# A change to a kernel

A Trainium2 kernel in raw Bass. Each change is traced through the code before it is run; then its result is given, and at the end why.

## The inputs

From the reference program:

~~~python
kernel_name = 'mk_xattn_seq_d4_seqx_r8_3917e2'
~~~

The reference program's inputs, by name, type and shape:

~~~text
x: float32 [2, 512, 128]
ctx_512: float32 [2, 77, 64]
mask_BxSxS_ik0: int32 [2, 512, 512]
mask_Bx1xS2_if1: int32 [2, 1, 77]
L0_xattn_Wq: float32 [128, 128]
L0_xattn_bq: float32 [128]
L0_xattn_Wk: float32 [64, 128]
L0_xattn_bk: float32 [128]
L0_xattn_Wv: float32 [64, 128]
L0_xattn_bv: float32 [128]
L0_xattn_gamma: float32 [128]
L0_xattn_beta: float32 [128]
L1_xattn_Wq: float32 [128, 128]
L1_xattn_bq: float32 [128]
L1_xattn_Wk: float32 [64, 128]
L1_xattn_bk: float32 [128]
L1_xattn_Wv: float32 [64, 128]
L1_xattn_bv: float32 [128]
L1_xattn_Wo: float32 [128, 128]
L1_xattn_bo: float32 [128]
L2_xattn_norm_g: float32 [128]
L2_xattn_norm_b: float32 [128]
L2_xattn_sa_kv: float32 [6, 128, 2048]
L2_xattn_sa_q: float32 [6, 128, 1024]
L2_xattn_sa_ow: float32 [6, 1024, 128]
L2_xattn_sa_ob: float32 [6, 128]
L2_xattn_ca_kv: float32 [6, 64, 2048]
L2_xattn_ca_q: float32 [6, 128, 1024]
L2_xattn_ca_ow: float32 [6, 1024, 128]
L2_xattn_ca_ob: float32 [6, 128]
L2_xattn_ff_w1: float32 [6, 128, 512]
L2_xattn_ff_b1: float32 [6, 512]
L2_xattn_ff_w2: float32 [6, 512, 128]
L2_xattn_ff_b2: float32 [6, 128]
L2_xattn_pre_g: float32 [6, 128]
L2_xattn_pre_b: float32 [6, 128]
L3_xattn_Wq: float32 [128, 128]
L3_xattn_bq: float32 [128]
L3_xattn_Wk: float32 [64, 128]
L3_xattn_bk: float32 [128]
L3_xattn_Wv: float32 [64, 128]
L3_xattn_bv: float32 [128]
L3_xattn_gamma: float32 [128]
L3_xattn_beta: float32 [128]
~~~

## The kernel

This version passes the check below. Parts that the changes do not touch are left out, as marked.

~~~python
from contextlib import ExitStack
import concourse.bass as bass
from concourse import mybir
F32 = mybir.dt.float32
I32 = mybir.dt.int32
ALU = mybir.AluOpType
ACT = mybir.ActivationFunctionType
AX = mybir.AxisListType.X
B, T, E = 2, 512, 128
M, CD = 77, 64
L, H, D, FF = 6, 16, 64, 512
P = 128
NT = B * T // P
TB = T // P
NPAIR = H * D // P
NF = FF // P
KEYS = T - P
BIG = 1.0e30
EPS_LATENT, EPS_DEC = 1e-6, 1e-5
STEPS = 3
SLOTS = 5
LEAD = 4
BM = B * M
WIDTH = 6
XHEADS = (6, 6, 4)
TRIPLE = [0, P, 3 * M]
def cross_starts(heads):
    cuts = [c + 3 * M * i for i in range(heads // 3) for c in TRIPLE[:2]]
    if heads % 3:
        cuts.append(heads // 3 * 3 * M)
    return cuts + [heads * M]
XBLK = [len(cross_starts(h)) - 1 for h in XHEADS]
NBLK = sum(XBLK)
assert XBLK == [4, 4, 3]
def block_heads(blk):
    pair = sorted((blk // 2 * 3 + blk % 2, min(blk // 2 * 3 + blk % 2 + 1, H - 1)))
    if pair[0] == pair[1]:
        return pair[0] - 1, pair[0]
    return tuple(sorted(pair, key=lambda h: h % 2))
def key_column(h):
    return h // 3 * 2 * P + h % 3 * M
def value_runs(i):
    runs, left = [], list(range(WIDTH * i, min(WIDTH * i + WIDTH, H)))
    while left:
        h = left.pop(0)
        if h + 2 in left and key_column(h + 2) == key_column(h) + BM:
            left.remove(h + 2)
            runs.append((h, 2))
        else:
            runs.append((h, 1))
    return runs
def cross_runs(r):
    runs, left = [], list(range(NBLK))
    while left:
        run = [left.pop(0)]
        while run[-1] + 4 in left and block_heads(run[-1] + 4)[r] == block_heads(run[-1])[r] + 6:
            run.append(run[-1] + 4)
            left.remove(run[-1])
        runs.append((run[0], len(run)))
    return runs
CROSS_RUNS = [cross_runs(r) for r in range(2)]
N_CAOW = sum(len(runs) for runs in CROSS_RUNS)
class Ring:
    def __init__(self, name, order, banks):
        self.name, self.banks = name, banks
        self.index = {e: i for i, e in enumerate(order)}
        self.total = [len(range(k, len(order), banks)) for k in range(banks)]
        assert len(self.index) == len(order)
    def bank(self, event):
        return self.index[event] % self.banks
    def count(self, event):
        return self.index[event] // self.banks + 1
    def full(self, event):
        return f"{self.name}_full{self.bank(event)}"
    def free(self, event):
        return f"{self.name}_free{self.bank(event)}"
    def value(self, event, l):
        return l * self.total[self.bank(event)] + self.count(event)
class Group:
    def __init__(self, cross, wide, j, b, index, of, phase):
        self.cross, self.wide, self.j, self.b, self.index, self.phase = cross, wide, j, b, index, phase
        self.heads = XHEADS[index] if cross else 1 if wide else TB
        self.head0 = sum(XHEADS[:index]) if cross else index * self.heads
        self.keys = M if cross else T if wide else P
        self.columns = self.heads * self.keys
        self.starts = cross_starts(self.heads) if cross else [k * P for k in range(TB + 1)]
        self.blocks = len(self.starts) - 1
        self.block0 = sum(XBLK[:index]) if cross else 0
        self.first, self.last = index == 0, index == of - 1
        self.g_slot = index % 4 if wide else b * TB + index
        self.v_slot = 4 + index % 4 if wide else b * TB + index
WEIGHTS = [("tq", i) for i in range(2)] + [("cq", i) for i in range(2)] + [(kind, i) for i in range(3) for kind in ("ck", "cv")] \
    + [("cG", i, r) for i in range(3) for r in range(2)]
LAG = {"out": 3}
FILL = 3
CV0_AT = (13, 17, 18, 24, 25, 26)
CV_AT = (4, 4, 4, 22, 23, 25)
# ... lines 98 to 100 left out
WEIGHTS_AT = (24, 23, 31, 32, 33, 33, 35, 35, 37, 37, 40, 40, 42, 42, 45, 44)
# ... lines 102 to 105 left out
LAST_AT = (8, 10, 12, 13, 17, 18)
FEED0 = ((8, 8, 9, 9), 10, (13, 14, 15, 15))
FEED1 = ((9, 8, 9, 9), 10, (15, 18, 19, 21))
class Unit:
    def __init__(self, name, wide, layers):
        self.name, self.wide, self.layers = name, wide, layers
        enter = 48 if wide else 8
# ... lines 113 to 132 left out
        self.early = [[] for _ in range(self.ticks)]
        self.jobs = [[] for _ in range(self.ticks)]
        self.norm = [[] for _ in range(self.ticks)]
        self.evict_o = [[] for _ in range(self.ticks)]
        self.attend = [[] for _ in range(self.ticks)]
        for g, group in enumerate(self.groups):
            for blk in range(group.blocks):
# ... lines 140 to 143 left out
                self.attend[at].append((g, blk))
        {"fast": self.place, "wide": self.place_wide, "end": self.place_end}[name]()
        self.tick_of_job = {e: t for t in range(self.ticks) for e in self.early[t] + self.jobs[t]}
        self.ring = Ring(name, [e for t in range(self.ticks) for e in self.early[t] + self.jobs[t]], 3)
        self.norms = [e for t in range(self.ticks) for e, step in self.norm[t] if step == STEPS - 1]
        self.score_at, self.exp_at, self.sum_at = ([[] for _ in range(self.ticks)] for _ in range(3))
        last = 0
        for n in range(self.chunks):
            group = self.groups[n // TB]
            made = ("G", group.j, group.b, group.index)
            if group.cross:
                made = ("cG", group.j, group.index, 1)
            elif not wide:
                made = ("G", group.j, group.b, group.index // 2, 1)
            ready = self.tick_of_job[made] + 2 if made in self.tick_of_job else 0
# ... lines 159 to 165 left out
    def normalise(self, at, event, by_step):
        for step in range(STEPS):
            self.norm[at + by_step[step]].append((event, step))
    def after_attention(self, j, b, cross, at, steps=(2, 3, 4, 5, 6, 7)):
        assert steps[1] + LAG.get("fin", 1) <= steps[2] <= steps[3] <= steps[4]
        self.evict_o[at + steps[0]].append(4 * j + 2 * cross + b)
        self.jobs[at + steps[1]].append(("fin", j, b, cross))
        self.normalise(at, ("xn", j, b, 1 + cross), steps[2:5])
        self.early[at + steps[5]].append(("xn", j, b, 1 + cross))
    def feed_forward(self, j, b, at, hidden, out, norm):
        for f in range(NF):
            self.jobs[at + hidden[f]].append(("h", j, b, f))
        self.jobs[at + out].append(("out", j, b))
        if j + 1 < self.layers:
            assert out + LAG["out"] <= norm[0] <= norm[1] <= norm[2]
            self.normalise(at, ("xn", j + 1, b, 0), norm[0:3])
            self.early[at + norm[3]].append(("xn", j + 1, b, 0))
    def self_operands(self, j, b, at, when):
        for i in range(2):
            kv, keys, values = when[3 * i:3 * i + 3]
            self.jobs[at + kv] += [("k", j, b, i), ("v", j, b, i)]
            self.jobs[at + keys] += [("G", j, b, i, 0), ("G", j, b, i, 1)]
            self.jobs[at + values] += [("V", j, b, i, 0), ("V", j, b, i, 1)]
    def last_attention(self, b, at, steps):
        turned, scores, exps, scaled, values, norm = steps
        self.jobs[at + turned].append(("x3", self.layers, b))
        self.jobs[at + scores].append(("s3", self.layers, b))
        self.late[at + exps].append(("exp3", b))
        self.late[at + scaled].append(("scale3", b))
        self.jobs[at + values].append(("p3", self.layers, b))
        assert values < norm
        self.normalise(at + norm, ("z", self.layers, b, 3), (0, 0, 0))
    def last_operands(self, at):
        for i, what in enumerate(("k3", "v3", "g3")):
            self.jobs[at[i]].append((what, self.layers, 0))
    def place_end(self):
        self.last_operands((0, 1, 3))
        for b in range(B):
            self.last_attention(b, 2 + b, (1, 4, 7, 8, 10, 12))
    def place(self):
        for b in range(B):
            self.early[1 + 4 * b].append(("xn", 0, b, 0))
        first = [[(kind, 0, i) for kind in ("ck", "cv")] for i in range(3)] + [[("cG", 0, i, r) for r in range(2)] for i in range(3)]
        for events, dt in zip(first, WEIGHTS0_AT, strict=True):
            self.jobs[1 + dt] += events
        self.jobs[8].append(("small", 0))
        self.self_operands(0, 0, 1, (0, 2, 3, 4, 6, 7))
        for j in range(self.layers):
            s0, s1, x0, x1 = (self.start[j, k] for k in range(4))
            after = self.end[j, 3]
            for i, dt in enumerate(CV_AT if j > 0 else CV0_AT):
                self.jobs[s0 + dt].append(("cV", j, i // 3, i % 3))
            self.self_operands(j, 1, s0, SELF1_AT)
            self.after_attention(j, 0, 0, s1, AFTER_S0)
            self.after_attention(j, 1, 0, x0, AFTER_S1)
            if j + 1 < self.layers:
                for (kind, *i), dt in zip(WEIGHTS, WEIGHTS_AT, strict=True):
                    self.jobs[s1 + dt].append((kind, j + 1, *i))
                self.self_operands(j + 1, 0, x1, SELF0_AT)
            self.after_attention(j, 0, 1, x1, AFTER_X0)
            self.feed_forward(j, 0, x1, *FEED0)
# ... lines 227 to 232 left out
    def place_wide(self):
# ... lines 234 to 236 left out
        for t, (kind, *i) in enumerate(WEIGHTS):
            self.jobs[t].append((kind, 0, *i))
        for i in range(6):
            self.jobs[len(WEIGHTS) + i].append(("cV", 0, i // 3, i % 3))
        for b in range(B):
            for p in range(NPAIR):
                at = self.start[0, b] + 8 * p - 13
                self.jobs[at].append(("k", 0, b, p))
                self.jobs[at + 1].append(("v", 0, b, p))
                for i in range(2):
                    self.jobs[at + 2 + i].append(("G", 0, b, 2 * p + i))
                    self.jobs[at + 5 + 4 * i].append(("V", 0, b, 2 * p + i))
        self.after_attention(0, 0, 0, self.start[0, 1])
        self.after_attention(0, 1, 0, self.start[0, 2])
        self.after_attention(0, 0, 1, self.start[0, 3])
        self.feed_forward(0, 0, self.start[0, 3], (8, 8, 9, 9), 10, ())
        self.after_attention(0, 1, 1, self.end[0, 3])
        self.feed_forward(0, 1, self.end[0, 3], (8, 8, 9, 9), 10, ())
FAST = Unit("fast", False, L)
WIDE = Unit("wide", True, 1)
END = Unit("end", False, 0)
PRE_CQ = [("cq", 0, i) for i in range(2)]
PRE_TQ = [("tq", 0, i) for i in range(2)]
PRE = Ring("pre", PRE_CQ + PRE_TQ, 3)
SQUARES = 4
ON_VECTOR = {"v", "V", "ck", "cv", "cV", "fin", "out", "v3", "s3", "p3"}
def by_vector(ring, event):
    return event[0] in ON_VECTOR and event[:2] != ("ck", 0)
def turned_by_vector(unit, n):
    return unit.groups[n // TB].cross or n % 2 == 1
N_SMALL = 6 * 16
SMALL_ROWS = L * (4 + NF)
def build(nc, a, out):
    with ExitStack() as ctx:
        def sb(name, shape, dt=F32):
            return ctx.enter_context(nc.sbuf_tensor(name, shape, dt))
        sems = {}
        def sem(name):
            if name not in sems:
                sems[name] = ctx.enter_context(nc.semaphore(name))
            return sems[name]
        def loaded(s, name):
            return (sem("L3_in"), 8 * 16) if s == "L3" else (sem(f"{s}_{name}_in"), 16)
        ident = sb("ident", [P, P])
        ones = sb("ones", [P, 1])
        X = sb("X", [P, NT, E])
        XN = sb("XN", [P, NT, E])
        ctx_in = XN[:, 0:2, :].rearrange("p b (d c) -> p b d c", d=2)
        XT = sb("XT", [P, B * T])
# ... lines 286 to 300 left out
        GV = sb("GV", [P, 16, T])
        G, V = GV[:, 0:8, :], GV[:, 8:16, :].rearrange("p s (t e) -> p s t e", t=TB)
# ... lines 303 to 306 left out
        PT = sb("PT", [P, 2, TB, T])
# ... lines 308 to 315 left out
        w1, w2 = sb("w1", [P, FF]), sb("w2", [P, NF, E])
        small = sb("small", [P, L, 4 + NF])
        b2 = sb("b2", [P, L, E])
        norm_g, norm_b = sb("norm_g", [P, 1]), sb("norm_b", [P, 1])
        OUTER = ["L0", "L1"]
# ... lines 321 to 343 left out
        OP = sb("OP", [P, B, T])
# ... lines 345 to 350 left out
        def bank(name):
            return ctx.enter_context(nc.psum_tensor(name, [P, T], F32))
# ... lines 353 to 356 left out
        def bank_of(ring, event):
            return W_ps[ring.bank(event)]
        def tiles(ap):
            return ap.rearrange("p (t e) -> p t e", e=P)
        def row(v):
            return v.rearrange("(a n) -> a n", a=1).broadcast_to([P, v.shape[0]])
        def by_key(ap, group):
            return ap[:, 0:group.columns].rearrange("p (h k) -> p h k", k=group.keys)
        def col(v):
            return v.rearrange("(p a) -> p a", a=1)
        def half(h):
            return slice(h % 2 * D, h % 2 * D + D)
        block = ctx.enter_context(nc.Block())
        @block.sync
        def _(sp):
            def layer(name, l):
                v = a["L2_xattn_" + name]
                v = v[bass.ds(l, 1)]
                return v.rearrange("a p n -> p (a n)") if len(v.shape) == 3 else v
            def heads(name, l):
                return a["L2_xattn_" + name][bass.ds(l, 1)].rearrange("a (g p) n -> p (a g) n", p=P)
            def load_q(l):
                sp.dma_start(saq[:], layer("sa_q", l)).then_inc(sem("saq_in"), 16)
            def load_kv(l):
                sp.dma_start(sakv[:], layer("sa_kv", l)).then_inc(sem("sakv_in"), 16)
            def load_o(l):
                sp.dma_start(saow[:], heads("sa_ow", l)).then_inc(sem("saow_in"), 16)
            def load_cross_q(l):
                sp.dma_start(caq[:], layer("ca_q", l)).then_inc(sem("caq_in"), 16)
            def load_cross_kv(l):
                for h in range(2):
                    sp.dma_start(cakv[half(h), :], layer("ca_kv", l)[:, h * H * D:(h + 1) * H * D])\
                      .then_inc(sem("cakv_in"), 16)
            def load_cross_o(l):
                v = a["L2_xattn_ca_ow"][bass.ds(l, 1)].rearrange("a (h d) n -> d (a h) n", d=D)
                for r in range(2):
                    for blk, n in CROSS_RUNS[r]:
                        h = block_heads(blk)[r]
                        sp.dma_start(caow[half(r), blk:blk + 4 * n - 3:4, :], v[:, h:h + 6 * n - 5:6, :])\
                          .then_inc(sem("caow_in"), 16)
            def load_ff(l):
                sp.dma_start(w1[:], layer("ff_w1", l)).then_inc(sem("ff_in"), 16)
                sp.dma_start(w2[:], heads("ff_w2", l)).then_inc(sem("ff_in"), 16)
            def load(s, *names):
                w = f"{s}_xattn_"
                place = {"Wq": wq[s], "Wk": wk[s], "Wv": wv[s], "bq": bq[s], "bk": bk[s]}
                for name in names:
                    v = a[w + name]
                    sp.dma_start(place[name][:], col(v) if name in ("bq", "bk") else v).then_inc(loaded(s, name)[0], 16)
            def load_rows(s, dst, name):
                sp.dma_start(dst[:], row(a[f"{s}_xattn_{name}"])).then_inc(loaded(s, name)[0], 16)
            def load_col(s, dst, name):
                sp.dma_start(dst[:], col(a[f"{s}_xattn_{name}"])).then_inc(sem(f"{s}_{name}_col_in"), 16)
            def load_small(l, n):
                names = ("sa_ob", "ca_ob", "pre_g", "pre_b")
                for c, name in enumerate(names):
                    v = a["L2_xattn_" + name][bass.ds(l, n)]
                    sp.dma_start(small[:, 0:n, c], v.rearrange("l p -> p l"), allow_slow_non_contiguous=True)\
                      .then_inc(sem("small_in"), 16)
                v = a["L2_xattn_ff_b1"][bass.ds(l, n)]
                for f in range(NF):
                    sp.dma_start(small[:, 0:n, 4 + f], v[:, f * P:(f + 1) * P].rearrange("l p -> p l"),
                                 allow_slow_non_contiguous=True).then_inc(sem("small_in"), 16)
                v = a["L2_xattn_ff_b2"][bass.ds(l, n)].rearrange("(a l) p -> a l p", a=1)
                sp.dma_start(b2[:, 0:n, :], v.broadcast_to([P, n, E])).then_inc(sem("small_in"), 16)
            def load_small_rows():
                for c, name in enumerate(("sa_ob", "ca_ob", "pre_g", "pre_b")):
                    sp.dma_start(small_rows[c * L:c * L + L, :], a["L2_xattn_" + name][0:L]).then_inc(sem("small_in"), 16)
                sp.dma_start(small_rows[4 * L:, :], a["L2_xattn_ff_b1"][0:L].rearrange("l (f p) -> (l f) p", p=P))\
                  .then_inc(sem("small_in"), 16)
                sp.dma_start(b2[:], a["L2_xattn_ff_b2"][0:L].rearrange("(a l) p -> a l p", a=1).broadcast_to([P, L, E]))\
                  .then_inc(sem("small_in"), 16)
            for d in range(2):
                sp.dma_start(ctx_in[0:M, :, d, :], a["ctx_512"].rearrange("b m c -> m b c")).then_inc(sem("ctx_in"), 16)
            load("L0", "Wk", "bk", "Wq", "bq", "Wv")
            load_rows("L0", bv["L0"], "bv")
            load("L1", "Wk", "bk", "Wq", "bq", "Wv")
            load_col("L0", gam_col, "gamma")
            load_col("L0", bet_col, "beta")
            load_col("L1", bv_col, "bv")
            sp.dma_start(wo1[:], a["L1_xattn_Wo"]).then_inc(sem("L1_Wo_in"), 16)
            load_rows("L0", bet["L0"], "beta")
            load_rows("L1", bo1, "bo")
            load_rows("L0", gam["L0"], "gamma")
            load_cross_q(0)
            load_q(0)
            load_kv(0)
            load_cross_kv(0)
            sp.dma_start(norm_g[:], col(a["L2_xattn_norm_g"])).then_inc(sem("norm_in"), 16)
            sp.dma_start(norm_b[:], col(a["L2_xattn_norm_b"])).then_inc(sem("norm_in"), 16)
            load_o(0)
            sp.dma_start(cross_bias[:].bitcast(I32), a["mask_Bx1xS2_if1"].rearrange("b a m -> a b m").broadcast_to([P, B, M]))\
              .then_inc(sem("cross_mask_in"), 16)
            load_small_rows()
            def emptied(unit, event, l):
                sp.wait_ge(sem(unit.ring.free(event)), unit.ring.value(event, l))
            sp.wait_ge(sem("L1_done"), 1)
            load_cross_o(0)
            load_ff(0)
            sp.wait_ge(sem("X_biased"), B)
            load("L3", "Wk", "Wq", "bk", "bq", "Wv")
            load_rows("L3", bv["L3"], "bv")
            load_rows("L3", gam["L3"], "gamma")
            load_rows("L3", bet["L3"], "beta")
            sp.wait_ge(sem("flag"), 1)
            general = sp.value_load(flag[0:1, 0:1], min_val=0, max_val=1)
            with sp.If(general < 1):
                for j in range(L):
                    if j > 0:
                        emptied(FAST, ("out", j - 1, 1), 0)
                        load_ff(j)
                    if j + 1 < L:
                        for event in (("cq", j, 1), ("cv", j, 2), ("tq", j, 1), ("ck", j, 2)):
                            if event in FAST.ring.index:
                                emptied(FAST, event, 0)
                            else:
                                sp.wait_ge(sem(PRE.free(event)), PRE.value(event, 0))
                        load_q(j + 1)
                        load_cross_q(j + 1)
# ... lines 476 to 502 left out
        def _(gp):
            nc.gpsimd.memset(ident[:], 0.0).then_inc(sem("gp_zero"), 1)
            gp.wait_ge(sem("gp_zero"), 1)
            nc.gpsimd.affine_select(out=ident[:], in_=ident[:], compare_op=ALU.not_equal, fill=1.0, base=0,
                                    pattern=[[-1, P]], channel_multiplier=1).then_inc(sem("consts"), 1)
# ... lines 508 to 510 left out
            def root(name, ts, count):
                gp.wait_ge(sem(name + "_var"), count)
                nc.gpsimd.tensor_tensor(rstd[:, ts], veps[:, ts], minus_half[:, ts], ALU.pow)\
                  .then_inc(sem(name + "_rstd"), 1)
            gp.wait_ge(sem("late_mask_in"), 16)
            nc.gpsimd.tensor_scalar(late_bias[:], full_bias[:, :, KEYS:T].bitcast(I32), 0, BIG, ALU.is_equal, ALU.mult)\
              .then_inc(sem("late_bias"), 1)
            gp.wait_ge(sem("L1_bq_in"), 16)
            nc.gpsimd.tensor_copy(bq_wide[:], bq["L1"][:].broadcast_to([P, P])).then_inc(sem("bq_wide"), 1)
            gp.wait_ge(sem("minus_half"), 1)
            root("L0", slice(0, TB), 1)
            root("L0", slice(TB, NT), 2)
            gp.wait_ge(sem("L0_beta_in"), 16)
            gp.wait_ge(sem("L1_bo_in"), 16)
            nc.gpsimd.tensor_tensor(bo1[:], bo1[:], bet["L0"][:], ALU.add).then_inc(sem("bo_beta"), 1)
            gp.wait_ge(sem("L0_gamma_in"), 16)
            gp.wait_ge(sem("bo_beta"), 1)
            gp.wait_ge(sem("L0_norm"), B)
            for b in range(B):
                rows = X[:, b * TB:(b + 1) * TB, :]
                nc.gpsimd.tensor_tensor(rows, XN[:, b * TB:(b + 1) * TB, :],
                                        gam["L0"][:].unsqueeze(1).broadcast_to([P, TB, E]), ALU.mult)\
                  .then_inc(sem("X_scaled"), 1)
                gp.wait_ge(sem("X_scaled"), b + 1)
                nc.gpsimd.tensor_tensor(rows, rows, bo1[:].unsqueeze(1).broadcast_to([P, TB, E]), ALU.add)\
                  .then_inc(sem("X_biased"), 1)
            for b in range(B):
                root("first", slice(b * TB, (b + 1) * TB), b + 1)
            def decoder(unit, l):
                for t in range(unit.ticks):
                    for n in unit.sum_at[t]:
                        s, group = n % SLOTS, unit.groups[n // TB]
                        gp.wait_ge(sem(f"{unit.name}_rsum"), l * unit.chunks + n + 1)
                        if group.heads == 1:
                            rows, r = tiles(Pb[:, s, :]), rsum[:, s, 0:1].unsqueeze(2).broadcast_to([P, TB, P])
                        else:
                            rows = by_key(Pb[:, s, :], group)
                            r = rsum[:, s, 0:group.heads].unsqueeze(2).broadcast_to([P, group.heads, group.keys])
                        nc.gpsimd.tensor_tensor(rows, rows, r, ALU.mult).then_inc(sem(f"{unit.name}_weights"), 1)
                    for event, step in unit.norm[t]:
                        if step == 1:
                            root(unit.name, slice(event[2] * TB, event[2] * TB + TB),
                                 l * len(unit.norms) + unit.norms.index(event) + 1)
                    for event, step in unit.norm[t - 1] if t > 0 else []:
                        if event[0] == "xn" and event[3] == 2 and step == STEPS - 1:
                            _, j, b, w = event
                            gp.wait_ge(sem(f"{unit.name}_norm"), l * len(unit.norms) + unit.norms.index(event) + 1)
                            gp.wait_ge(sem("small_in"), N_SMALL + 144 * l)
                            rows = X[:, b * TB:(b + 1) * TB, :]
                            nc.gpsimd.tensor_tensor(rows, rows, b2[:, j, :].unsqueeze(1).broadcast_to([P, TB, E]), ALU.add)\
                              .then_inc(sem(f"{unit.name}_b2"), 1)
            gp.wait_ge(sem("flag"), 1)
            general = gp.value_load(flag[0:1, 0:1], min_val=0, max_val=1)
            with gp.If(general < 1):
                decoder(FAST, 0)
            with gp.Else():
                with gp.Fori(0, L) as l:
                    decoder(WIDE, l)
                decoder(END, 0)
        @block.tensor
        def _(pe):
            def turned(src, b, bank):
                for t in range(TB):
                    last = nc.tensor.transpose(bank[:, t * P:(t + 1) * P], src[:, b * TB + t, :], ident[:])
                return last
            def key_operands(s, bank, l=0):
                pe.wait_ge(*loaded(s, "Wk"))
                if s == "L3":
                    pe.wait_ge(*loaded(s, "Wq"))
                return nc.tensor.matmul(bank[:, 0:BM], wk[s][:], ctxT[0:CD, :], start=True, stop=True)
            def value_operand(s, bank):
                pe.wait_ge(*loaded(s, "Wv"))
                for b in range(B):
                    last = nc.tensor.matmul(bank[0:M, b * P:(b + 1) * P], ctxT[0:CD, b * M:(b + 1) * M], wv[s][:],
                                            start=True, stop=True)
                return last
            def key_biases(s, bank):
                pe.wait_ge(*loaded(s, "bq"))
                for b in range(B):
                    last = nc.tensor.matmul(bank[0:M, b:b + 1], kTo[s][:, b, :], bq[s][:], start=True, stop=True)
                return last
            def token_values(s, b, bank):
                for t in range(TB):
                    last = nc.tensor.matmul(bank[:, t * P:(t + 1) * P], OP[0:M, b, t * P:(t + 1) * P],
                                            vo[s][0:M, b, :], start=True, stop=True)
                return last
            def read(ring, events, l, to_fill=()):
                need = [0] * ring.banks
                for e in events:
                    need[ring.bank(e)] = max(need[ring.bank(e)], ring.count(e))
                for e in to_fill:
                    if ring is FAST.ring and ring.count(e) == 1:
                        pe.wait_ge(sem(f"pre_free{ring.bank(e)}"), PRE.total[ring.bank(e)])
                    need[ring.bank(e)] = max(need[ring.bank(e)], ring.count(e) - 1)
                for k in range(ring.banks):
                    if need[k]:
                        pe.wait_ge(sem(f"{ring.name}_free{k}"), l * ring.total[k] + need[k])
            def made(ring, events, l, to_fill=()):
                read(ring, [e for e in events if e in ring.index], l, to_fill)
                if ring is not PRE:
                    read(PRE, [e for e in events if e not in ring.index], 0)
            def work(ring, event, l, unit=None):
                what, j = event[0], event[1]
                if what == "ck" or event[-1] == 0 and (what == "cG" or what in ("G", "V") and not unit.wide):
                    return
                w, fills = bank_of(ring, event), [event]
# ... lines 617 to 643 left out
                    for c, p in enumerate(pairs):
                        for h in range(2):
                            last = nc.tensor.matmul(halves[h][:, c * BM:(c + 1) * BM], wqTc[half(h), p * P:(p + 1) * P],
                                                    kTc[half(h), p * BM:(p + 1) * BM], start=True, stop=True)
                            if c == len(pairs) - 1 and h == 0:
                                last.then_inc(sem(ring.full(even)), 1)
                elif what == "cV":
                    _, _, b, i = event
                    pe.wait_ge(sem("caow_in"), 16 * N_CAOW * n_in)
                    made(ring, [("cv", j, i)], l, fills)
                    for c, blk in enumerate(range(4 * i, min(4 * i + 4, NBLK))):
                        last = nc.tensor.matmul(w[:, c * P:(c + 1) * P], vTb[:, b, blk * P:(blk + 1) * P], caow[:, blk, :],
                                                start=True, stop=True)
                elif what == "small":
                    made(ring, [], l, fills)
                    pe.wait_ge(sem("small_in"), N_SMALL)
                    last = nc.tensor.transpose(w[:, 0:SMALL_ROWS], small_rows[:], ident[0:SMALL_ROWS, 0:SMALL_ROWS])
                elif what in ("k", "v"):
                    _, _, b, i = event
                    pe.wait_ge(sem("sakv_in"), 16 * n_in)
                    made(ring, [("xn", j, b, 0)], l, fills)
                    c0 = (what == "v") * H * D
                    if unit.wide:
                        c = c0 + i * P
                        last = nc.tensor.matmul(w[:], sakv[:, c:c + P], XT[:, b * T:(b + 1) * T], start=True, stop=True)
                    else:
                        for p in range(TB):
                            c = c0 + (i * TB + p) * P
                            last = nc.tensor.matmul(w[:, p * P:(p + 1) * P], sakv[:, c:c + P],
                                                    XT[:, b * T + KEYS:(b + 1) * T], start=True, stop=True)
                elif what == "G":
                    b = event[2]
                    if unit.wide:
                        p, h = divmod(event[3], 2)
                        made(ring, [("k", j, b, p), ("tq", j, p // TB)], l, fills)
# ... lines 679 to 692 left out
                elif what == "V":
                    b = event[2]
                    pe.wait_ge(sem("saow_in"), 16 * n_in)
                    if unit.wide:
                        p, h = divmod(event[3], 2)
                        made(ring, [("v", j, b, p)], l, fills)
# ... lines 699 to 719 left out
                elif what == "xn":
                    b = event[2]
                    made(ring, [], l, fills)
                    if not unit.wide and event[2:] == (0, 2):
                        for t in range(2 * FILL):
                            nc.tensor.matmul(w[:, t % TB * P:(t % TB + 1) * P], ident[:], ident[:], start=True, stop=True)
# ... lines 726 to 768 left out
                last.then_inc(sem(ring.full(event)), 1)
            def pre(*events):
                for event in events:
                    work(PRE, event, 0)
            def keep(n):
                for i in range(n):
                    nc.tensor.transpose(W_ps[2][:, i % TB * P:(i % TB + 1) * P], ident[:], ident[:])
# ... lines 776 to 821 left out
            def second_tokens(b):
                pe.wait_ge(sem("L0_norm"), b + 1)
                turned(XN, b, T_ps[b]).then_inc(sem("B_turned"), 1)
            def second_scores(b):
                pe.wait_ge(sem("L1_G_sb"), 1)
                pe.wait_ge(sem("B_xt"), b + 1)
                for t in range(TB):
                    last = nc.tensor.matmul(T_ps[b][:, t * P:t * P + M], XT[:, (b * TB + t) * P:(b * TB + t + 1) * P],
                                            Go["L1"][:, b, :], start=True, stop=True)
                last.then_inc(sem("L1_scores"), 1)
            def second_turn(b):
                pe.wait_ge(sem("L1_exp"), b + 1)
                for t in range(TB):
                    last = nc.tensor.transpose(T_ps[b][0:M, t * P:(t + 1) * P], P1[:, b, t * M:(t + 1) * M], ident[:])
                last.then_inc(sem("L1_turned"), 1)
            def second_values(b):
                pe.wait_ge(sem("L1_wT"), b + 1)
                for t in range(TB):
                    last = nc.tensor.matmul(T_ps[b][:, t * P:(t + 1) * P], OP[0:M, b, t * P:(t + 1) * P],
                                            vo["L1"][0:M, b, :], start=True, stop=True)
                last.then_inc(sem("L1_out"), 1)
# ... lines 843 to 848 left out
                last = nc.tensor.matmul(S_ps[0][0:M, i * P:(i + 1) * P], vT1[:, i, :], wo1[:], start=True, stop=True)
            last.then_inc(sem("L1_vo"), 1)
            pre(*PRE_CQ)
            second_turn(0)
            second_tokens(1)
            pe.wait_ge(sem("L1_vo_sb"), 1)
            second_values(0)
            second_scores(1)
            pre(*PRE_TQ)
            pe.wait_ge(sem("bad_rows"), 1)
            pe.wait_ge(sem("unmasked"), SQUARES)
            pe.wait_ge(sem("L1_c_sb"), 1)
            nc.tensor.matmul(S_ps[1][0:1, 0:1 + SQUARES], ones[:], bad_parts[:], start=True, stop=True).then_inc(sem("bad_sum"), 1)
            second_turn(1)
            second_values(1)
            pe.wait_ge(sem("pads_zero"), 1)
            pe.wait_ge(sem("flag"), 1)
            general = pe.value_load(flag[0:1, 0:1], min_val=0, max_val=1)
            def decoder(unit, l):
                C, ring = unit.chunks, unit.ring
                def scores(n):
                    g, qt = divmod(n, TB)
                    group = unit.groups[g]
                    j, b = group.j, group.b
                    if qt == 0:
                        keys = [("G", j, b, group.index)]
                        if group.cross:
                            keys = [("cG", j, group.index, h) for h in range(2)]
                        elif not unit.wide:
                            keys = [("G", j, b, group.index // 2, h) for h in range(2)]
                        made(ring, keys + [("xn", j, b, int(group.cross))], l)
# ... lines 880 to 887 left out
                def turn(n):
                    if n < 2:
                        pe.wait_ge(sem("L1_done"), n + 1)
                    pe.wait_ge(sem(f"{unit.name}_weights"), l * C + n + 1)
                    if n >= 2:
                        pe.wait_ge(sem(f"{unit.name}_turned_sb{n % 2}"), l * (C // 2) + n // 2)
                    group = unit.groups[n // TB]
                    for t in range(group.blocks):
                        k0, k1 = group.starts[t:t + 2]
                        last = nc.tensor.transpose(T_ps[n % 2][0:k1 - k0, t * P:(t + 1) * P],
                                                   Pb[:, n % SLOTS, k0:k1], ident[:])
                    last.then_inc(sem(f"{unit.name}_turned"), 1)
                def attend(g, blk):
# ... lines 901 to 903 left out
                    if blk == 0:
# ... lines 905 to 908 left out
                        if not group.cross:
                            values = [("V", j, b, group.index // 2, h) for h in range(2)]
                            made(ring, [("V", j, b, group.index)] if unit.wide else values, l)
                        elif group.first:
                            made(ring, [("cV", j, b, i) for i in range(3)], l)
# ... lines 914 to 919 left out
                if unit is not FAST:
                    for k in range(PRE.banks):
                        pe.wait_ge(sem(f"pre_free{k}"), PRE.total[k])
                for t in range(unit.ticks):
                    for n in unit.score_at[t]:
# ... lines 925 to 929 left out
                    if t in unit.chunk_at:
                        turn(unit.chunk_at[t])
                    for event in unit.jobs[t]:
                        work(ring, event, l, unit)
                for k in range(ring.banks):
# ... lines 935 to 942 left out
        def _(act):
            shrink = -float(E) ** -0.5
            def key_copy(s, bank):
                act.wait_ge(*loaded(s, "bk"))
                return nc.scalar.activation(kTo[s][:].rearrange("p b m -> p (b m)"), bank[:, 0:BM], ACT.Identity, bias=bk[s][:])
            def score_copy(s, bank):
                return nc.scalar.activation(Go[s][:].rearrange("p b m -> p (b m)"), bank[:, 0:BM], ACT.Copy, scale=shrink)
            def token_exponential(s, b):
                nc.scalar.activation(OP[0:M, b, :], OP[0:M, b, :], ACT.Exp, bias=omin[0:M, b:b + 1], scale=-1.0,
                                     accum_out=osum[0:M, b:b + 1]).then_inc(sem(s + "_exp"), 1)
            def work(ring, event, l, unit=None):
# ... lines 954 to 982 left out
                elif what == "xn":
                    _, _, b, which = event
                    if which == 2:
                        if unit.wide:
                            act.wait_ge(sem("small_in"), N_SMALL + 144 * l)
                        g, bb = small[:, j, 2:3], small[:, j, 3:4]
                    else:
# ... lines 990 to 1004 left out
                last.then_inc(sem(ring.free(event)), 1)
            def pre(*events):
                for event in events:
                    work(PRE, event, 0)
            def load_mask(columns, name):
                act.dma_start(full_bias[:, :, columns].bitcast(I32),
                             a["mask_BxSxS_ik0"][:, :, columns].rearrange("b (t p) k -> p (b t) k", p=P)).then_inc(sem(name), 16)
# ... lines 1012 to 1050 left out
            def tokens(b):
                act.wait_ge(sem("B_turned"), b + 1)
                nc.scalar.activation(XT[:, b * T:(b + 1) * T], T_ps[b][:], ACT.Identity, bias=bet_col[:], scale=gam_col[:])\
                  .then_inc(sem("B_xt"), 1)
            def early_masks(i):
                n = NT // SQUARES
                act.wait_ge(sem("mask_in"), 16)
                nc.scalar.activation(GV[:, (0, 2, 12, 14)[i]:(0, 2, 12, 14)[i] + n, 0:KEYS],
                                     full_bias[:, n * i:n * i + n, 0:KEYS].bitcast(I32),
                                     ACT.Square, accum_out=bad_parts[:, 1 + i:2 + i]).then_inc(sem("unmasked"), 1)
            def second_exponentials(b):
                act.wait_ge(sem("L1_masked"), b + 1)
                for t in range(TB):
                    cols = slice(t * M, (t + 1) * M)
                    i = b * TB + t
                    last = nc.scalar.activation(P1[:, b, cols], P1[:, b, cols], ACT.Exp, bias=omin[:, i:i + 1], scale=-1.0,
                                                accum_out=osum[:, i:i + 1])
                last.then_inc(sem("L1_exp"), 1)
            def second_weights(b):
                act.wait_ge(sem("L1_turned"), b + 1)
                nc.scalar.activation(OP[0:M, b, :], T_ps[b][0:M, :], ACT.Copy).then_inc(sem("L1_wT"), 1)
            tokens(0)
            act.wait_ge(sem("L1_vo"), 1)
            nc.scalar.activation(vo["L1"][0:M, :, :], S_ps[0][0:M, 0:B * P].rearrange("p (b e) -> p b e", b=B),
                                 ACT.Copy).then_inc(sem("L1_vo_sb"), 1)
            early_masks(0)
            second_exponentials(0)
            second_weights(0)
            tokens(1)
            pre(*PRE_CQ)
            early_masks(1)
            early_masks(2)
            early_masks(3)
            second_exponentials(1)
            second_weights(1)
            pre(*PRE_TQ)
            def decoder(unit, l):
                C, ring = unit.chunks, unit.ring
                def exponentials(n):
                    act.wait_ge(sem(f"{unit.name}_masked"), l * C + n + 1)
                    s = n % SLOTS
                    group = unit.groups[n // TB]
                    w = group.keys
                    for t in range(group.heads):
                        last = nc.scalar.activation(Pb[:, s, t * w:(t + 1) * w], Pb[:, s, t * w:(t + 1) * w], ACT.Exp,
                                                    bias=mn[:, s, t:t + 1], scale=-1.0, accum_out=sums[:, s, t:t + 1])
                    last.then_inc(sem(f"{unit.name}_exp"), 1)
                def evacuate_turned(n):
                    gr, qt = divmod(n, TB)
                    group = unit.groups[gr]
                    act.wait_ge(sem(f"{unit.name}_turned"), l * C + n + 1)
                    if gr >= 2 and qt < 2:
                        act.wait_ge(sem(f"{unit.name}_attended"), l * len(unit.groups) + gr - 1)
                    nc.scalar.activation(PT[:, gr % 2, 0:group.blocks, qt * P:(qt + 1) * P],
                                         tiles(T_ps[n % 2][:, 0:group.blocks * P]), ACT.Copy)\
                      .then_inc(sem(f"{unit.name}_turned_sb{n % 2}"), 1)
                for t in range(unit.ticks):
                    if t - 1 in unit.chunk_at and not turned_by_vector(unit, unit.chunk_at[t - 1]):
                        evacuate_turned(unit.chunk_at[t - 1])
                    for event in unit.early[t - 1] + unit.jobs[t - 1] if t > 0 else []:
                        work(ring, event, l, unit)
                    for what, b in unit.late[t]:
                        if what == "exp3":
                            act.wait_ge(sem(ring.free(("s3", unit.layers, b))), ring.value(("s3", unit.layers, b), l))
                            token_exponential("L3", b)
                    for n in unit.exp_at[t]:
                        exponentials(n)
                    for phase in unit.evict_o[t]:
                        j, k = divmod(phase, 4)
                        last_group = max(g for g, x in enumerate(unit.groups) if x.phase == phase)
                        act.wait_ge(sem(f"{unit.name}_attended"), l * len(unit.groups) + last_group + 1)
                        if unit.wide:
                            act.wait_ge(sem("small_in"), N_SMALL + 144 * l)
                        nc.scalar.activation(oT[:, k % B, :], sum_ps[:], ACT.Identity, bias=small[:, j, k // B:k // B + 1])\
                          .then_inc(sem(f"{unit.name}_oT"), 1)
            act.wait_ge(sem("flag"), 1)
# ... lines 1127 to 1134 left out
        def _(dve):
# ... lines 1136 to 1154 left out
            def batch(b):
                return slice(b * TB, (b + 1) * TB)
            def value_copy(s, bank):
                dve.wait_ge(*loaded(s, "bv"))
                for b in range(B):
                    last = nc.vector.tensor_tensor(vo[s][0:M, b, :], bank[0:M, b * P:(b + 1) * P], bv[s][0:M, :], ALU.add)
                return last
            def token_least(b, bank):
                return nc.vector.tensor_tensor_reduce(out=OP[0:M, b, :], in0=bank[0:M, :],
                                                      in1=c_key[0:M, b:b + 1].broadcast_to([M, T]), scale=1.0, scalar=3.4e38,
                                                      op0=ALU.add, op1=ALU.min, accum_out=omin[0:M, b:b + 1])
            def scaled_values(s, b):
                dve.wait_ge(sem(s + "_exp"), b + 1)
                nc.vector.reciprocal(orec[0:M, b:b + 1], osum[0:M, b:b + 1])
                dve.drain()
                nc.vector.tensor_scalar(vo[s][0:M, b, :], vo[s][0:M, b, :], orec[0:M, b:b + 1], None, ALU.mult)\
                  .then_inc(sem(s + "_vo"), 1)
            def work(ring, event, l, unit=None):
# ... lines 1173 to 1214 left out
                last.then_inc(sem(ring.free(event)), 1)
            def pre(*events):
                for event in events:
                    work(PRE, event, 0)
# ... lines 1219 to 1234 left out
            def latent_residual(b):
                dve.wait_ge(sem("L1_exp"), b + 1)
                nc.vector.reciprocal(orec[:, batch(b)], osum[:, batch(b)])
                dve.wait_ge(sem("X_biased"), b + 1)
                dve.wait_ge(sem("L1_out"), b + 1)
                dve.drain()
                for t in range(TB):
                    i = b * TB + t
                    last = nc.vector.scalar_tensor_tensor(X[:, i, :], T_ps[b][:, t * P:(t + 1) * P], orec[:, i:i + 1],
                                                          X[:, i, :], ALU.mult, ALU.add)
                last.then_inc(sem("L1_done"), 1)
            def second_least(b):
                dve.wait_ge(sem("L1_scores"), b + 1)
                for t in range(TB):
                    i = b * TB + t
                    last = nc.vector.tensor_tensor_reduce(out=P1[:, b, t * M:(t + 1) * M], in0=T_ps[b][:, t * P:t * P + M],
                                                          in1=c_row[:, b, :], scale=1.0, scalar=3.4e38,
                                                          op0=ALU.add, op1=ALU.min, accum_out=omin[:, i:i + 1])
                last.then_inc(sem("L1_masked"), 1)
# ... lines 1254 to 1296 left out
                def reciprocals(n):
                    k = unit.groups[n // TB].heads
                    dve.wait_ge(sem(f"{unit.name}_exp"), l * C + n + 1)
                    nc.vector.reciprocal(rsum[:, n % SLOTS, 0:k], sums[:, n % SLOTS, 0:k])\
                      .then_inc(sem(f"{unit.name}_rsum"), 1)
                def evacuate_turned(n):
                    gr, qt = divmod(n, TB)
                    group = unit.groups[gr]
                    dve.wait_ge(sem(f"{unit.name}_turned"), l * C + n + 1)
                    if gr >= 2 and qt < 2:
                        dve.wait_ge(sem(f"{unit.name}_attended"), l * len(unit.groups) + gr - 1)
                    nc.vector.tensor_copy(PT[:, gr % 2, 0:group.blocks, qt * P:(qt + 1) * P],
                                          tiles(T_ps[n % 2][:, 0:group.blocks * P]))\
                      .then_inc(sem(f"{unit.name}_turned_sb{n % 2}"), 1)
                def finish(b):
                    dve.drain()
                    rows = X[:, batch(b), :]
                    dve.wait_ge(*loaded("L3", "gamma"))
                    nc.vector.tensor_tensor(rows, rows, gam["L3"][:].unsqueeze(1).broadcast_to([P, TB, E]), ALU.mult)
                    dve.drain()
                    dve.wait_ge(*loaded("L3", "beta"))
                    nc.vector.tensor_tensor(rows, rows, bet["L3"][:].unsqueeze(1).broadcast_to([P, TB, E]), ALU.add)\
                      .then_inc(sem("out_ready"), 1)
# ... lines 1320 to 1349 left out
_OUT_SHAPE = (2, 512, 128)
def kernel(**inputs):
# ... lines 1352 to 1357 left out
    for name, value in inputs.items():
        v = _np.ascontiguousarray(value)
        arrays[f"in_{name}"] = v
        args[name] = nc.dram_tensor(f"in_{name}", v.shape, _mybir.dt.from_np(v.dtype), kind="ExternalInput").ap()
    out = nc.dram_tensor("out_x", _OUT_SHAPE, _mybir.dt.float32, kind="ExternalOutput").ap()
# ... lines 1363 to 1366 left out
~~~

## The check

Each version is built for the chip and then run in the instruction-level simulator with its race detector on. The run must end, and the outputs must be finite and agree with the reference within bounds. A version can fail by a data race, a semaphore race, a deadlock, NaN or inf, wrong values, a read of memory that it has not written, or a refusal by the build. The simulator fills memory that was never written with NaN and refuses most reads of bytes that still belong to an earlier tile. The race detector takes semaphore waits and drains, with what follows from them, as order. Queue order serves between TensorE's matmuls and transposes, except in the row-tile case below; on another engine it does not order a compute instruction's write after an earlier compute instruction's read, whatever the distance. It also counts as data races, when nothing orders them, two engines on one PSUM bank and 32-partition quadrant, reads included; two matmuls from different row tiles of one tiling mode into one bank and quadrant; and two Pool instructions in which different Q7 cores both read or both write the same 16 partitions, the cores being counted from each operand's start partition. A wait on an engine's compute instruction covers its earlier compute instructions. Most reads of SBUF or PSUM bytes last written under another tensor's name are refused, padding included.

## Change 1, to the kernel above

~~~diff
--- before.py
+++ after.py
@@ -208,7 +208,6 @@
         first = [[(kind, 0, i) for kind in ("ck", "cv")] for i in range(3)] + [[("cG", 0, i, r) for r in range(2)] for i in range(3)]
         for events, dt in zip(first, WEIGHTS0_AT, strict=True):
             self.jobs[1 + dt] += events
-        self.jobs[8].append(("small", 0))
         self.self_operands(0, 0, 1, (0, 2, 3, 4, 6, 7))
         for j in range(self.layers):
             s0, s1, x0, x1 = (self.start[j, k] for k in range(4))
@@ -257,7 +256,7 @@
 END = Unit("end", False, 0)
 PRE_CQ = [("cq", 0, i) for i in range(2)]
 PRE_TQ = [("tq", 0, i) for i in range(2)]
-PRE = Ring("pre", PRE_CQ + PRE_TQ, 3)
+PRE = Ring("pre", PRE_CQ + PRE_TQ + [("small", 0)], 3)
 SQUARES = 4
 ON_VECTOR = {"v", "V", "ck", "cv", "cV", "fin", "out", "v3", "s3", "p3"}
 def by_vector(ring, event):
@@ -424,8 +423,6 @@
                     sp.dma_start(small_rows[c * L:c * L + L, :], a["L2_xattn_" + name][0:L]).then_inc(sem("small_in"), 16)
                 sp.dma_start(small_rows[4 * L:, :], a["L2_xattn_ff_b1"][0:L].rearrange("l (f p) -> (l f) p", p=P))\
                   .then_inc(sem("small_in"), 16)
-                sp.dma_start(b2[:], a["L2_xattn_ff_b2"][0:L].rearrange("(a l) p -> a l p", a=1).broadcast_to([P, L, E]))\
-                  .then_inc(sem("small_in"), 16)
             for d in range(2):
                 sp.dma_start(ctx_in[0:M, :, d, :], a["ctx_512"].rearrange("b m c -> m b c")).then_inc(sem("ctx_in"), 16)
             load("L0", "Wk", "bk", "Wq", "bq", "Wv")
@@ -440,6 +437,7 @@
             load_rows("L0", gam["L0"], "gamma")
             load_cross_q(0)
             load_q(0)
+            load_small_rows()
             load_kv(0)
             load_cross_kv(0)
             sp.dma_start(norm_g[:], col(a["L2_xattn_norm_g"])).then_inc(sem("norm_in"), 16)
@@ -447,7 +445,8 @@
             load_o(0)
             sp.dma_start(cross_bias[:].bitcast(I32), a["mask_Bx1xS2_if1"].rearrange("b a m -> a b m").broadcast_to([P, B, M]))\
               .then_inc(sem("cross_mask_in"), 16)
-            load_small_rows()
+            sp.dma_start(b2[:], a["L2_xattn_ff_b2"][0:L].rearrange("(a l) p -> a l p", a=1).broadcast_to([P, L, E]))\
+              .then_inc(sem("small_in"), 16)
             def emptied(unit, event, l):
                 sp.wait_ge(sem(unit.ring.free(event)), unit.ring.value(event, l))
             sp.wait_ge(sem("L1_done"), 1)
@@ -656,7 +655,7 @@
                                                 start=True, stop=True)
                 elif what == "small":
                     made(ring, [], l, fills)
-                    pe.wait_ge(sem("small_in"), N_SMALL)
+                    pe.wait_ge(sem("small_in"), N_SMALL - 16)
                     last = nc.tensor.transpose(w[:, 0:SMALL_ROWS], small_rows[:], ident[0:SMALL_ROWS, 0:SMALL_ROWS])
                 elif what in ("k", "v"):
                     _, _, b, i = event
@@ -861,6 +860,7 @@
             nc.tensor.matmul(S_ps[1][0:1, 0:1 + SQUARES], ones[:], bad_parts[:], start=True, stop=True).then_inc(sem("bad_sum"), 1)
             second_turn(1)
             second_values(1)
+            pre(("small", 0))
             pe.wait_ge(sem("pads_zero"), 1)
             pe.wait_ge(sem("flag"), 1)
             general = pe.value_load(flag[0:1, 0:1], min_val=0, max_val=1)
@@ -1083,7 +1083,7 @@
             early_masks(3)
             second_exponentials(1)
             second_weights(1)
-            pre(*PRE_TQ)
+            pre(*PRE_TQ, ("small", 0))
             def decoder(unit, l):
                 C, ring = unit.chunks, unit.ring
                 def exponentials(n):
~~~

### Trace

1. The hunks in order.
- `place`: the job ("small", 0) leaves tick 8 of FAST, so the FAST ring loses one entry.
- `PRE` ring: gains ("small", 0) as fifth event; touches `pre_full*`, `pre_free*`, `W_ps`.
- `load_small_rows`: loses the b2 DMA; five DMAs into `small_rows` remain, each adding 16 to `small_in`.
- SP: the call moves to between `load_q(0)` and `load_kv(0)`; the b2 DMA stands alone after the `cross_bias` DMA, still adding 16 to `small_in`.
- PE "small": the wait goes from `N_SMALL` (96) to `N_SMALL - 16` (80).
- PE: `pre(("small", 0))` after `second_values(1)`.
- ACT: `pre(*PRE_TQ, ("small", 0))`.

2. PRE ring arithmetic. The order is cq0, cq1, tq0, tq1, small, with indices 0 to 4 over three banks: 0, 1, 2, 0, 1. The totals are [2, 2, 1]. For small, bank is 1 and count is 2. `made(ring, [], l, fills)` gives need[1] = 1, so PE waits `pre_free1 >= 1`, which is the ACT evacuation of cq1. The transpose fills `W_ps[1]` only after that, and no bank conflict with cq1's reader arises.

3. Does PE issue match the ACT consumption? PE does PRE_CQ, PRE_TQ, small; ACT does PRE_CQ, PRE_TQ, small. `by_vector` is false for "small", since it is not in `ON_VECTOR`, so ACT owns the copy. ACT reaches it after `second_weights(1)`, which needs `L1_turned >= 2` from `second_turn(1)`, earlier on PE. No cycle is visible. ACT's branch body is in the left-out part of `work`.

4. Handover to FAST. For an event with count 1, `read` waits `pre_free{k} >= PRE.total[k]`; bank 1 now needs 2, the second being the small copy. The total is computed, so it follows the new ring. FAST indices after the removed job shift, but they are recomputed from `self.jobs`. PE cannot refill bank 1 before ACT has emptied it.

5. Readers of `small`. `evict_o` uses `bias=small[:, j, ...]` on ACT after `attended`. PE reached those attends after FAST fills that waited on `pre_free1 >= 2`, so the copy is complete and ordered before that read. The GpSimd b2 add waits `small_in >= 96`, all six DMAs, b2 included. That closes.

6. Operands: `small_rows` has 4*6 + 6*4 = 48 rows, and the transpose writes `w[:, 0:48]` with a 48x48 identity, as before. It fits one bank. Whether `small_rows` shares storage with another tensor is not printed; no SP wait stands between the old and the new place of its loads, so their ordering against other engines is unchanged, though the PE read comes earlier.

7. The wait of 80. Which increments can meet it? The increments on `small_in` are sa_ob 16, ca_ob 16, pre_g 16, pre_b 16, ff_b1 16, and b2 16, total 96. The intent is that 80 means the first five have landed. Between ff_b1's DMA and b2's DMA, SP issues `load_kv(0)`, `load_cross_kv(0)`, norm_g, norm_b, `load_o(0)` and cross_bias, with no `sp.wait_ge` among them. The first printed SP wait after is `L1_done >= 1`, behind b2. So b2 is in flight with no dependency on the five, nor on PE having passed its wait.

8. Could queue order save it? The Trainium skill's DMA page says completion is not FIFO per issuing engine, and that two DMAs in flight sharing one semaphore can let an intermediate count pass before the earlier has fully landed. Thus sa_ob + ca_ob + pre_g + pre_b + b2 = 80 satisfies PE's wait while ff_b1 may still be writing `small_rows[24:48]`. Before the change the threshold was 96, the sum of all, which only the full set can meet.

9. Comparison with other shared semaphores: `L3_in` is waited at 8*16, its whole total; `caow_in` at 16*N_CAOW*n_in, all of a layer's runs. The L0 and L1 loads take one semaphore per name. The new wait is a partial count with a later, unordered increment outstanding. In practice b2 is issued much later and PE arrives late, so values would likely be right; the order is nevertheless not established.

10. Wide branch: the ACT write of `small` now precedes the branch, while SP's later reloads of `small` are left out, so nothing is claimed there.

11. Ranking. Ring counts, banks and later readers hold. The fault is the wait for 80 on `small_in`, which different sets of DMA increments can meet; it exists on every schedule because nothing orders b2's increment after it. The same gap leaves ff_b1's write unordered with the transpose's read, but the semaphore fault is met at the wait itself, ahead of the read. The forecast is a semaphore race.

Verdict before the run: it fails with a semaphore race (chance of passing: 12 in 100).

### Result

The version failed with a semaphore race.

~~~text
SemaphoreRace: PE (I-2008) waits for semaphore $121 small_in >= 80, which can be met by SP (I-74) (incremented it to 16), SP (I-75) (incremented it to 32), SP (I-76) (incremented it to 48), SP (I-77) (incremented it to 64), SP (I-78) (incremented it to 80) and also by SP (I-75) (incremented it to 32), SP (I-76) (incremented it to 48), SP (I-77) (incremented it to 64), SP (I-78) (incremented it to 80), SP (I-86) (incremented it to 96): on hardware the wait may pass after either.
~~~

## Trying a fix

Steps 7 and 8 found this fault. The PE wait `small_in >= 80` (I-2008) is met by SP I-74 to I-78, the five `small_rows` loads, or by I-75 to I-78 with I-86, the `b2` load that reaches 96. The edited `N_SMALL - 16` set it off; the row loads need a count of their own.

~~~diff
--- before.py
+++ after.py
@@ -264,5 +264,5 @@
 def turned_by_vector(unit, n):
     return unit.groups[n // TB].cross or n % 2 == 1
-N_SMALL = 6 * 16
+N_SMALL = 16
 SMALL_ROWS = L * (4 + NF)
 def build(nc, a, out):
@@ -421,7 +421,7 @@
             def load_small_rows():
                 for c, name in enumerate(("sa_ob", "ca_ob", "pre_g", "pre_b")):
-                    sp.dma_start(small_rows[c * L:c * L + L, :], a["L2_xattn_" + name][0:L]).then_inc(sem("small_in"), 16)
+                    sp.dma_start(small_rows[c * L:c * L + L, :], a["L2_xattn_" + name][0:L]).then_inc(sem("small_rows_in"), 16)
                 sp.dma_start(small_rows[4 * L:, :], a["L2_xattn_ff_b1"][0:L].rearrange("l (f p) -> (l f) p", p=P))\
-                  .then_inc(sem("small_in"), 16)
+                  .then_inc(sem("small_rows_in"), 16)
             for d in range(2):
                 sp.dma_start(ctx_in[0:M, :, d, :], a["ctx_512"].rearrange("b m c -> m b c")).then_inc(sem("ctx_in"), 16)
@@ -656,5 +656,5 @@
                 elif what == "small":
                     made(ring, [], l, fills)
-                    pe.wait_ge(sem("small_in"), N_SMALL - 16)
+                    pe.wait_ge(sem("small_rows_in"), 5 * 16)
                     last = nc.tensor.transpose(w[:, 0:SMALL_ROWS], small_rows[:], ident[0:SMALL_ROWS, 0:SMALL_ROWS])
                 elif what in ("k", "v"):
~~~

`small_rows_in` receives exactly five increments of 16, so only all row loads meet 80. `small_in` starts with the `b2` load alone, and `N_SMALL` of 16 keeps the waits of GpSimd and ACT, with their `144 * l`, in step. The early transpose and the moved loads stay. One semaphore is added. The remaining risk is a left-out use of `small_in`, of the storage of `small_rows`, or of `small` in the wide branch; it weighs little. Chance of passing: 85 in 100.

The patched version passed the check.

The run confirms that giving the row loads their own count closes the race; the patched version was not run on a chip. It is a cure: `small_rows_in` reaches 80 only when all five row loads have landed, and the early transpose and moved loads stay. It costs one semaphore. `N_SMALL` and the `144 * l` terms rest partly on left-out SP lines, as the forecast allows. The printed lines show no other such wait to mend.

## Why change 1 failed

The deciding rule, from the message, is that a wait must not be satisfiable by different sets of increments. The Trainium skill's DMA page supports it: completion is not FIFO per issuing engine, and in-flight DMAs sharing a semaphore can fill each other's count. The kernel before the change shared the semaphore too, but waited for the whole sum. On a chip the transpose could read `small_rows` before one load landed (not run); b2's later issue makes that less likely but does not exclude it.

The trace in hindsight. The forecast was right, and by the real cause. Steps 7 and 8 decided it, and both hold. Step 8's sample left out ff_b1, while the message leaves out the first load; both are instances of the same any-five-of-six count. The unordered transpose read of step 11 follows from the same gap, and the patched version does not have it, because its 80 needs all five row loads. Step 3 noted that ACT's branch body in `work` is left out, step 6 could not see what storage `small_rows` has, and the passing run raised no objection to either.

To carry over. When a wait on a semaphore shared by several DMAs is lowered to start a consumer earlier, list every DMA that can increment it before the wait is met. If one outside the needed set is ordered neither after the wait nor after the increments that the wait counts, either order that DMA after one of these, or give one of the two sets its own semaphore and make each reader wait on the one that covers its data.
